# A change to a kernel

A Trainium2 kernel in raw Bass for eight cores. Each change is traced through the code before it is run; then its result is given, and at the end why.

## The inputs

The reference program's inputs, by name, type and shape, before any split over the cores:

~~~text
L0_attn_x: float32 [8, 512, 128]
L0_attn_w_qkv: float32 [384, 128]
L0_attn_w_proj: float32 [128, 128]
L0_attn_b_proj: float32 [128]
L0_ffn_Wr: float32 [128, 8]
L0_ffn_br: float32 [8]
L0_ffn_W1: float32 [8, 128, 128]
L0_ffn_b1: float32 [8, 128]
L0_ffn_W2: float32 [8, 128, 128]
L0_ffn_b2: float32 [8, 128]
L1_attn_Wq: float32 [128, 128]
L1_attn_bq: float32 [128]
L1_attn_Wk: float32 [128, 128]
L1_attn_bk: float32 [128]
L1_attn_Wv: float32 [128, 128]
L1_attn_bv: float32 [128]
L1_attn_Wo: float32 [128, 128]
L1_attn_bo: float32 [128]
L1_ffn_w_gate: float32 [352, 128]
L1_ffn_w_up: float32 [352, 128]
L1_ffn_w_down: float32 [128, 352]
~~~

## The kernel

This version passes the check below. Parts that the changes do not touch are left out, as marked.

~~~python
from contextlib import ExitStack
import concourse.bass as bass
from concourse import mybir
CORES = 8
P = 128
T, D = 512, 128
NT = T // P
H, DH = 16, 8
HG = 4
G = H // HG
E = 8
CAP = CORES * T // E
I = 352
IP = 384
IC = IP // P
BLOCK = 16
U = H * NT
LAG = 26
PVLAG = 2
LAST_LAG, LAST_PVLAG = 16, 8
HALF = T // 2
PAIR = 2
S_RING, RING = 2, 3
P_RING = 4
ROWS = 64
# ... lines 26 to 35 left out
EPS = 1e-5
# ... lines 37 to 41 left out
X = mybir.AxisListType.X
OWN, LAST = 0, CORES
UNITS = range(CORES + 1)
START = [n * U for n in range(CORES)] + [(CORES + 3) * U]
ATTENTION = [(at + 16 * g, (kind, g)) for g in range(G) for at, kind in ((15, "negsplit"), (19, "neg"))]
ATTENTION += [(at + 16 * (WITH * f + WITH - 1), (kind, f)) for f in range(G // WITH) for at, kind in (
# ... lines 48 to 54 stand in the diff
] + [(-33 + 7 * g, ("rows", g)) for g in range(G)]
PREPARE_BESIDE = [
    (-66, ("load",)), (-60, ("stats", 0)), (-58, ("ln", 0)), (-44, ("xT", 0)), (-36, ("q",)), (-32, ("qsplit",)),
    (-32, ("k",)), (-27, ("ksplit",)), (-14, ("xb",)), (-4, ("v",)),
# ... lines 59 to 66 left out
EXPERTS = [(130, ("gate",)), (132, ("xg",)), (138, ("maskT",)), (138, ("xgT",))]
EXPERTS += [(U * (2 + e // 4) + (12, 24, 44, 52)[e % 4], ("h", e)) for e in range(E)]
YSTEP = {(t, a): U * 4 + (12, 24, 44, 52)[2 * t + a] if t < 2 else (LAST - 1) * U + 101
         for t in range(NT) for a in range(2)}
EXPERTS += [(at, ("y", *n)) for n, at in YSTEP.items()]
# ... lines 72 to 89 stand in the diff
WARM = {
    OWN: [(-57, ("warm", 12, "consts")), (-23, ("warm", 16, "v"))],
    LAST - 1: [(99, ("warm", 5, "turned")), (112, ("warm", 4, "rstd2")), (114, ("warm", 3, "xn2")),
# ... lines 93 to 100 stand in the diff
def pieces_of(unit):
    if unit == OWN + 1:
        return sorted([(-START[unit] - 32, ("load",))] + ATTENTION + PREPARE_BESIDE[1:] + ROUTE_BESIDE,
                      key=lambda s: s[0])
    return ((ATTENTION_LAST if unit == LAST else ATTENTION)
            + (PREPARE_LAST + GATED if unit == LAST else PREPARE if unit == OWN else PREPARE_BESIDE)
            + ([] if unit == LAST else ROUTE_OWN if unit == OWN else ROUTE if unit == LAST - 1 else ROUTE_BESIDE)
            + (EXPERTS + LATER if unit == OWN else []) + (WEIGHTS if unit == LAST - 1 else []) + WARM.get(unit, []))
SCHEDULE = sorted(((START[unit] + at, piece, unit) for unit in UNITS for at, piece in pieces_of(unit)),
                  key=lambda s: s[0])
STEPS = range(SCHEDULE[0][0], SCHEDULE[-1][0] + 1)
# ... lines 112 to 118 stand in the diff
    for unit in UNITS:
        if 0 <= step - lag - START[unit] < U:
            return unit, step - lag - START[unit]
    return None
def turned_at(step):
    for unit in UNITS:
# ... lines 125 to 134 left out
    for unit in UNITS:
# ... lines 136 to 145 left out
def banks():
    of, turn, wide = {}, 0, 0
    for step in STEPS:
# ... lines 149 to 153 left out
        for piece, unit in AT_STEP[step]:
            if piece[0] in FILLING:
                if tile_at(step, 0):
                    of[piece, unit] = turn % RING
                    turn += 1
                elif turned_at(step):
                    of[piece, unit] = RING + wide % (BANKS - RING)
                    wide += 1
                else:
                    of[piece, unit] = wide % BANKS
# ... lines 164 to 170 stand in the diff
    if _piece[0] == "ln" and _last:
        XN_READER[_piece, _unit] = _last
    if _piece[0] == "xT":
# ... lines 174 to 189 left out
        if piece[0] not in ("proj", "logits") or tile_at(at, 0) is None:
# ... lines 191 to 201 left out
def ordinals():
    n, of = {}, {}
# ... lines 204 to 206 left out
    for step in STEPS:
# ... lines 208 to 213 left out
        for unit, block, cols in columns_at(step):
            if cols.stop == T:
                event("block", unit, block)
        for piece, unit in AT_STEP[step]:
# ... lines 218 to 226 left out
def upto(kind, *at):
    return ORDINAL[(kind,) + at] + 1
def times(piece, unit):
    return ORDINAL[("piece", piece), unit] + 1
def fills(piece, unit):
    return ORDINAL[("fill", BANK[piece, unit]), piece, unit] + 1
def two_layers(nc, x, wq0, wk0, wv0, wp0, bp0, wr, br, w1, b1, w2, b2,
               wq1, bq1, wk1, bk1, wv1, bv1, wo1, bo1, wg, wu, wd, earlier, out):
    with ExitStack() as ctx:
        def sb(name, shape, dt=F32):
            return ctx.enter_context(nc.sbuf_tensor(name, shape, dt))
        def sem(name):
            return ctx.enter_context(nc.semaphore(name))
        ident = sb("ident", [P, P])
        identb = sb("identb", [P, P], BF16)
        upto_here = sb("upto_here", [P, P], BF16)
        before = sb("before", [P, P], BF16)
        onesb = sb("onesb", [P, P], BF16)
        iota8 = sb("iota8", [P, NT, E], I32)
        power = sb("power", [P, NT])
# ... lines 247 to 252 left out
        wo = [sb(f"wo{l}", [P, P]) for l in range(2)]
        bo = [sb(f"bo{l}", [P, P]) for l in range(2)]
# ... lines 255 to 268 left out
        wamax, wscale, wrec = (sb(f"w{n}", [P, 3, IP // BLOCK]) for n in ("amax", "scale", "rec"))
# ... lines 270 to 282 left out
        oT = sb("oT", [P, T])
# ... lines 284 to 290 left out
        xb = [sb(f"xb{s}", [P, NT, D]) for s in range(2)]
        stats = sb("stats", [P, NT, 6])
        moments = sb("moments", [P, 4, NT, 2])
        var_eps = sb("var_eps", [P, 4, NT])
        rstd = sb("rstd", [P, 4, NT])
        xc = xq = sb("xc", [P, NT, D])
        xg = sb("xg", [P, NT, D])
        xgT = sb("xgT", [P, T])
        xn = sb("xn", [P, NT, D])
        xT = sb("xT", [P, T])
# ... lines 301 to 324 left out
        xamax, xscale, xrec = (sb(f"x{n}", [P, NT * D // BLOCK]) for n in ("amax", "scale", "rec"))
        free = prob[:].rearrange("p b h t -> p (b h t)")
        silu2, hm, y_out, hq = (free[:, at:at + n * w].rearrange("p (n w) -> p n w", n=n)
                                for at, n, w in ((0, NT, I), (NT * I, NT, I), (2 * NT * I, NT, D),
# ... lines 329 to 334 stand in the diff
        raw, wval, wmagic = (sb(name, [P, 3, IP])[:] for name in ("raw", "wval", "wmagic"))
        wgrid = wval
        def bank(name, *n):
            return ctx.enter_context(nc.psum_tensor(name, [P, *n, T], F32))
        ps_s = [bank(f"ps_s{n}", PAIR) for n in range(S_RING)]
        ps_pv = bank("ps_pv")
        ps_side = [bank(f"ps_ring{n}")[:] for n in range(RING)]
# ... lines 342 to 350 left out
        weights_in = [sem(f"weights_in{n}") for n in range(2)]
# ... lines 352 to 364 left out
        oT_ready = sem("oT_ready")
        stats_ready = sem("stats_ready")
# ... lines 367 to 374 left out
        copied = [sem(f"copied{n}") for n in range(BANKS)]
        var_ready = sem("var_ready")
        rstd_ready = [sem(f"rstd_ready{n}") for n in range(4)]
        xn_ready = [sem(f"xn_ready{n}") for n in range(4)]
# ... lines 379 to 381 left out
        xb_ready = sem("xb_ready")
        shifted_ready = sem("shifted_ready")
        expl_ready = sem("expl_ready")
        mask_ready = sem("mask_ready")
# ... lines 386 to 391 stand in the diff
        xq_ready = sem("xq_ready")
        tanh_ready = sem("tanh_ready")
# ... lines 394 to 400 left out
        hq_padded = sem("hq_padded")
        stored = sem("stored")
        SCALE = (float(DH) ** -0.5, float(D) ** -0.5)
# ... lines 404 to 406 left out
        loads = [[(dst[:], src) for dst, src in of] for of in (
# ... lines 408 to 428 left out
        def bcast(m, n):
            return m.unsqueeze(len(m.shape)).to_broadcast(list(m.shape) + [n])
        def blocks(m, d):
            return m.rearrange("p t (b k) -> p t b k", k=BLOCK)
        def wait_copied(engine, piece, unit):
            engine.wait_ge(copied[BANK[piece, unit]], fills(piece, unit))
        def wait_filled(engine, piece, unit):
            engine.wait_ge(filled[BANK[piece, unit]], fills(piece, unit))
# ... lines 437 to 456 left out
        def split_in_three(engine, op, part, src, rest, done, first=True):
# ... lines 458 to 467 left out
        def round_to_grid(engine, op, val, magic):
            op.tensor_tensor(val, val, magic, ALU.add)
            engine.drain()
            op.tensor_tensor(val, val, magic, ALU.subtract)
            engine.drain()
        def elementwise(engine, op, step, piece, unit):
# ... lines 474 to 477 left out
            if kind == "ln":
# ... lines 479 to 484 left out
                else:
# ... lines 486 to 488 left out
                    last = op.tensor_tensor(xn[:], xc[:], bcast(rstd[:, n, :], D), ALU.mult)
                last.then_inc(xn_ready[n], 1)
            if kind in ("qsplit", "ksplit"):
                j = "qk".index(kind[0])
                if unit == OWN:
                    engine.wait_ge(parts_ready[j], 1)
                    bank = BANK[(kind[0],), unit]
# ... lines 496 to 505 left out
            if kind == "xb":
                if unit == 0:
                    engine.wait_ge(bo_in, 16)
                if unit == LAST:
                    engine.wait_ge(weights_in[1], 16 * len(loads[1]))
                if unit >= 2:
                    wait_copied(engine, ("proj",), unit - 2)
                layer = layer_of(unit)
                op.tensor_tensor(xb[unit % 2][:], norm_of(layer, unit)[:],
                                 bo[layer][:].unsqueeze(1).to_broadcast([P, NT, D]), ALU.add)\
                  .then_inc(xb_ready, 1)
# ... lines 517 to 532 stand in the diff
                engine.wait_ge(hrec_ready, piece[1] + 1)
                op.tensor_tensor(blocks(hid[:, ts, :], I), blocks(hid[:, ts, :], I), bcast(hrec[:, ts, :], BLOCK),
                                 ALU.mult).then_inc(hv_ready, 1)
            if kind == "fmh":
                ts = slice(2 * piece[1], 2 * piece[1] + 2)
                engine.wait_ge(hm_ready, piece[1] + 1)
                round_to_grid(engine, op, hid[:, ts, :], hm[:, ts, :])
                for t in range(ts.start, ts.stop):
                    op.tensor_tensor(blocks(hq[:, t:t + 1, 0:I], I), blocks(hid[:, t:t + 1, :], I),
                                     bcast(hscale[:, t:t + 1, :], BLOCK), ALU.mult).then_inc(hq_ready[piece[1]], 1)
        block = ctx.enter_context(nc.Block())
        @block.sync
        def _(sp):
# ... lines 546 to 602 left out
            for a in range(2):
                wait_copied(sp, ("down", a), LAST)
                ts = slice(2 * a, 2 * a + 2)
# ... lines 606 to 608 left out
        def _(pool):
            gp = nc.gpsimd
# ... lines 611 to 617 left out
            def other_constants():
# ... lines 619 to 644 left out
                pool.drain()
                gp.memset(wval[:, 0, 0:1], 0.0).then_inc(raw_zeroed, 1)
            for step in STEPS:
                for piece, unit in AT_STEP[step]:
                    kind = piece[0]
                    if kind == "ln":
                        n = piece[1]
                        if (piece, unit) in XN_READER:
                            wait_copied(pool, *XN_READER[piece, unit])
                        pool.wait_ge(var_ready, upto("var", unit, n))
                        gp.tensor_scalar(var_eps[:, n, :], moments[:, n, :, 1], EPS, 0.0, ALU.add, ALU.add)
# ... lines 656 to 663 stand in the diff
                        pool.wait_ge(max_done, upto("pair", unit, last // PAIR - 1))
                        if upto("neg", unit, piece[1]) > 1:
                            wait_filled(pool, ("neg", piece[1] - 1 if piece[1] else G - 1), unit if piece[1] else unit - 1)
                        hs = slice(first // 8 % 2, first // 8 % 2 + of // 8)
                        neg = negmax[:, unit % 2, first:last].rearrange("p (h t a) -> p a h t", a=2, t=NT)
                        split_in_three(pool, gp, lambda n: negparts_by_part[:, n, :, hs], neg, negrest[:, :, hs],
                                       negparts_ready)
                    if kind == "place":
                        pool.wait_ge(weights_in[1], 16 * len(loads[1]))
                        for j in range(2):
# ... lines 674 to 679 stand in the diff
                          .then_inc(w_valued, 1)
                    if kind == "wround":
                        pool.wait_ge(w_magic, 1)
                        gp.tensor_tensor(wval, wval, wmagic, ALU.add)
                        pool.drain()
                        gp.tensor_tensor(wval, wval, wmagic, ALU.subtract)
                        pool.drain()
                        gp.tensor_tensor(blocks(wgrid, IP), blocks(wval, IP), bcast(wscale[:], BLOCK), ALU.mult)\
                          .then_inc(w_ready, 1)
                    if (piece, unit) == (("xb",), OWN):
                        pool.wait_ge(xn_ready[0], 1)
# ... lines 691 to 695 left out
        def _(act):
            sc = nc.scalar
# ... lines 698 to 702 left out
            for step in STEPS:
                at = turned_at(step)
                if at and at[1] % PAIR == 0:
                    for unit, u in ((at[0], at[1] + n) for n in range(PAIR)):
                        b, hh = turned_tile(unit, u)
                        bank = BANK[("turned", u), unit]
                        wait_filled(act, ("turned", u), unit)
                        if hh == 0 and upto("block", unit, b) > P_RING:
                            act.wait_ge(block_done, upto("block", unit, b) - P_RING)
                        sc.activation(prob[:, b % P_RING, hh, :], ps_side[bank], ACT.Exp).then_inc(copied[bank], 1)
                for piece, unit in AT_STEP[step]:
                    kind, side = piece[0], BANK.get((piece, unit), 0)
                    ps, ps_copied = ps_side[side], copied[side]
                    if kind == "rows" and unit == LAST:
                        send_rows(act, piece[1], unit, 1)
                    if kind == "neg":
                        wait_filled(act, piece, unit)
                        wait_sent(act, unit, piece[1])
# ... lines 721 to 727 stand in the diff
                    if kind in ("q", "k"):
                        layer, j = layer_of(unit), "qk".index(kind)
                        wait_filled(act, piece, unit)
                        scale = SCALE[layer] if j == 0 else 1.0
# ... lines 732 to 755 left out
                    if kind == "h":
                        e = piece[1]
                        if e == 0:
                            act.wait_ge(weights_in[0], 16 * len(loads[0]))
                        wait_filled(act, piece, unit)
                        sc.activation(hT[:, e, :], ps[:], ACT.Relu, bias=b1_sb[:, e:e + 1]).then_inc(ps_copied, 1)
                    if kind == "maskT":
                        act.wait_ge(raw_zeroed, 1)
                        wait_filled(act, piece, unit)
                        sc.activation(chosenT[0:E, :], ps[0:E, :], ACT.Copy)
                        sc.activation(otherT[0:E, :], ps[0:E, :], ACT.Copy, bias=1.0, scale=-1.0)\
# ... lines 767 to 773 stand in the diff
                    if kind == "wT":
                        n = piece[1]
                        wait_filled(act, piece, unit)
                        dst = wgu_T[:, n, 0:I] if n < 2 else wd_T[:].rearrange("p c k -> p (c k)")
                        sc.activation(dst, ps[:, 0:dst.shape[1]], ACT.Copy).then_inc(ps_copied, 1)
        @block.tensor
        def _(pe):
            te = nc.tensor
            pe.wait_ge(consts_ready, N_FIRST)
            def wait_side_free(step, piece, unit):
                wait_bank_free(pe, piece, unit)
                if BANK[piece, unit] >= RING and unit > OWN:
                    done = upto("pair", unit if unit == LAST and step > START[LAST] else LAST - 1, U // PAIR - 1)
                    pe.wait_ge(max_done, done)
# ... lines 788 to 795 stand in the diff
                for _ in range(n):
                    te.matmul(ps_pv[:], identb[:], zeros[:], start=True, stop=True)
            def event(name, unit):
                return {
# ... lines 800 to 813 stand in the diff
            for step in STEPS:
                at = tile_at(step, 0)
                if at and at[1] % PAIR == 0:
# ... lines 817 to 832 left out
                    warm = 2 if unit == OWN and u < LAG else 1 if unit == LAST and u < LAST_LAG else 0
                else:
                    scores, warm = [], 0
                at = turned_at(step)
                turned = at is not None and at[1] % PAIR == 0
# ... lines 838 to 844 left out
                for a in range(2):
                    if turned:
                        bank, rows = BANK[("turned", u + a), unit], slice(ROWS * a, ROWS * (a + 1))
# ... lines 848 to 856 left out
                for unit, b, cols in columns_at(step):
                    g, kt = b // NT, b % NT
                    if cols.start == 0:
                        if b == 0:
                            wait_copied(pe, ("v",), unit)
                        if kt == 0 and g % WITH == 0 and upto("o", unit, g // WITH) > 1:
                            pe.wait_ge(pv_read, upto("o", unit, g // WITH) - 1)
                        wait_copied(pe, ("turned", last_of(unit, b)), unit)
                    for hh in range(HG):
                        last = te.matmul(ps_pv[SQUARE * hh:SQUARE * (hh + 1), cols],
# ... lines 867 to 869 left out
                    if cols.stop == T:
                        last.then_inc(block_done, 1)
# ... lines 872 to 878 stand in the diff
                            wait_copied(pe, ("turned", U - 1), unit if step > START[unit] else unit - 1)
                        pe.wait_ge(*event(piece[2], unit))
                        keep_warm(piece[1])
                    if kind == "neg":
# ... lines 883 to 889 stand in the diff
                        for t in range(NT):
                            last = te.matmul(ps[:, P * t:P * (t + 1)], oT[:, P * t:P * (t + 1)], wo[layer][:],
                                             start=True, stop=True)
                        last.then_inc(ps_filled, 1)
                    if kind == "xT":
                        pe.wait_ge(xn_ready[piece[1]], times(piece, unit))
# ... lines 896 to 938 left out
                    if kind == "h":
                        e = piece[1]
                        te.matmul(ps[:], w1_sb[:, e, :], xgT[:], start=True, stop=False)
                        te.matmul(ps[:], elsewhere[:, e, :], otherT[:], start=False, stop=True)\
                          .then_inc(ps_filled, 1)
                    if kind == "y":
                        t, a = piece[1:]
                        tokens = slice(P * t, P * (t + 1))
                        if a == 0:
                            te.matmul(ps[:, 0:D], chosenT[:, tokens], b2_sb[:], start=True, stop=False)
                        for e in range(4 * a, 4 * a + 4):
                            last = te.matmul(ps[:, 0:D], hT[:, e, tokens], w2_sb[:, e, :], start=(a == 1 and e == 4),
# ... lines 951 to 958 stand in the diff
                                  start=True, stop=True).then_inc(ps_filled, 1)
                    if kind == "hqT":
                        t = piece[1]
                        pe.wait_ge(hq_ready[t // 2], t % 2 + 1)
                        pe.wait_ge(hq_padded, 1)
                        for c in range(IC):
                            last = te.transpose(ps[:, P * c:P * (c + 1)], hq[:, t, P * c:P * (c + 1)], ident[:])
                        last.then_inc(ps_filled, 1)
                    if kind == "down":
# ... lines 968 to 972 left out
                        last.then_inc(ps_filled, 1)
                    if kind == "wT":
                        n = piece[1]
                        pe.wait_ge(w_ready, 1)
                        for c in range(IC):
                            rows = P if n == 2 else min(P, I - P * c)
                            last = te.transpose(ps[:, P * c:P * c + rows], wgrid[0:rows, n, P * c:P * (c + 1)],
                                                ident[0:rows, 0:rows])
                        last.then_inc(ps_filled, 1)
        @block.vector
        def _(dve):
# ... lines 984 to 996 stand in the diff
                return lowered(rec)
            def magic_of(magic, val):
                ve.tensor_scalar(magic.bitcast(U32), val.bitcast(U32), 0x7F800000, None, ALU.bitwise_and)
                dve.drain()
                return ve.tensor_scalar(magic, magic, 1.0, 1.5 * 2.0 ** 22, ALU.max, ALU.mult)
# ... lines 1002 to 1005 left out
            for step in STEPS:
# ... lines 1007 to 1012 left out
                for at, piece, unit in vector_reads_at(step):
                    kind, side, slot = piece[0], BANK.get((piece, unit), 0), unit % 2
                    ps, ps_copied = ps_side[side], copied[side]
# ... lines 1016 to 1042 left out
                    if kind == "osum":
                        dve.wait_ge(pv_read, upto("o", unit, piece[1]))
                        ve.reciprocal(rsum[:], pv_turned[:, :, WITH * DH:WITH * (DH + 1)]).then_inc(rsum_ready, 1)
                    if kind == "oscale":
                        f = piece[1]
                        dve.wait_ge(rsum_ready, upto("o", unit, f))
                        values = slice(WITH * DH * f, WITH * DH * (f + 1))
                        ve.tensor_tensor(o_sb[:, :, values].rearrange("p b (n d) -> p b n d", n=WITH),
                                         pv_turned[:, :, 0:WITH * DH].rearrange("p b (n d) -> p b n d", n=WITH),
                                         bcast(rsum[:], DH), ALU.mult).then_inc(o_scaled, 1)
# ... lines 1053 to 1059 stand in the diff
                        ve.tensor_tensor(after[:], ps[:].rearrange("p (t d) -> p t d", t=NT), xb[slot][:], ALU.add)\
                          .then_inc(ps_copied, 1)
                    if kind == "v" and unit == LAST:
                        wait_filled(dve, piece, unit)
                        bias = bv1_sb[:].rearrange("p (h j) -> p h j", j=DH).unsqueeze(1)
                        ve.tensor_tensor(vx[slot][:, :, :, 0:DH], ps[:].rearrange("p (t h j) -> p t h j", t=NT, j=DH),
                                         bias.to_broadcast([P, NT, H, DH]), ALU.add).then_inc(ps_copied, 1)
                    if kind == "logits":
                        if unit == OWN:
                            dve.wait_ge(weights_in[0], 16 * len(loads[0]))
# ... lines 1070 to 1130 left out
                    if kind == "gated":
                        t, a = piece[1:]
                        wait_filled(dve, ("y", t, a), unit)
                        ps, ps_copied = ps_side[BANK[("y", t, a), unit]], copied[BANK[("y", t, a), unit]]
                        if a == 0:
                            ve.tensor_scalar(routed[:, t, :], ps[:, 0:D], gate[:, t:t + 1], None, ALU.mult)\
                              .then_inc(ps_copied, 1)
                        else:
                            dve.drain()
# ... lines 1140 to 1153 stand in the diff
                        ve.scalar_tensor_tensor(out=silu2[:, t, :], in0=silu2[:, t, :], scalar=1.0,
                                                in1=ps[:, 0:I], op0=ALU.add, op1=ALU.mult).then_inc(ps_copied, 1)
                    if kind == "hid":
                        t = piece[1]
# ... lines 1158 to 1164 stand in the diff
                        a = piece[1]
                        ts = slice(2 * a, 2 * a + 2)
                    if kind == "hmax":
                        for t in range(ts.start, ts.stop):
                            wait_copied(dve, ("up", t), unit)
                        maxima(hamax[:, ts, :], blocks(hid[:, ts, :], I)).then_inc(hamax_ready, 1)
                    if kind == "hscale":
                        dve.wait_ge(hamax_ready, a + 1)
                        scale_of(hscale[:, ts, :], hamax[:, ts, :]).then_inc(hscale_ready, 1)
                    if kind == "hrec":
                        dve.wait_ge(hscale_ready, a + 1)
                        ve.reciprocal(hrec[:, ts, :], hscale[:, ts, :]).then_inc(hinverse_ready, 1)
                    if kind == "hlow":
                        dve.wait_ge(hinverse_ready, a + 1)
                        lowered(hrec[:, ts, :]).then_inc(hrec_ready, 1)
                    if kind == "hmagic":
                        dve.wait_ge(hv_ready, a + 1)
# ... lines 1182 to 1187 stand in the diff
                    if kind == "wscale":
                        dve.wait_ge(raw_in, 16 * (len(raw_loads) + 1))
                        maxima(wamax[:], blocks(raw, IP))
                        scales(wamax[:], wscale[:], wrec[:]).then_inc(w_scaled, 1)
                    if kind == "wmagic":
                        dve.wait_ge(w_valued, 1)
                        magic_of(wmagic, wval).then_inc(w_magic, 1)
                    if kind == "place":
                        dve.wait_ge(biases_in, 16 * len(bias_loads))
                        ve.tensor_scalar(bq1s[:], bqk1[:, 0:1], SCALE[1], None, ALU.mult).then_inc(bias_scaled, 1)
# ... lines 1198 to 1226 left out
    for core in range(CORES):
# ... lines 1228 to 1237 left out
~~~

## The check

Each version is built for the chip and then run in the instruction-level simulator with its race detector on. The run must end, and the outputs must be finite and agree with the reference within bounds. A version can fail by a data race, a semaphore race, a deadlock, NaN or inf, wrong values, a read of memory that it has not written, or a refusal by the build. The simulator fills memory that was never written with NaN and refuses most reads of bytes that still belong to an earlier tile.

## Change 1, to the kernel above

~~~diff
--- before.py
+++ after.py
@@ -48,7 +48,7 @@
     (44, "o"), (46, "osum"), (48, "oscale"))] + [(98, ("oback",)), (100, ("proj",))]
 ATTENTION_LAST = [(at + 8 * q, (kind, q)) for q in range(H // PAIR) for at, kind in ((7, "negsplit"), (11, "neg"))]
 ATTENTION_LAST += [(at + 26 * f, (kind, f)) for f in range(G // WITH) for at, kind in (
-    (56, "o"), (58, "osum"), (60, "oscale"))] + [(88, ("oback",)), (90, ("proj",))]
+    (56, "o"), (58, "osum"), (60, "oscale"))] + [(84, ("open",)), (88, ("oback",)), (90, ("proj",)), (91, ("rest",))]
 PREPARE = [
     (-72, ("load",)), (-60, ("stats", 0)), (-58, ("ln", 0)), (-52, ("xT", 0)), (-48, ("q",)), (-45, ("qsplit",)),
     (-43, ("k",)), (-40, ("ksplit",)), (-24, ("v",)), (-57, ("xb",)),
@@ -72,18 +72,20 @@
 EXPERTS += [(at + (13 if n[0] > 1 else 3), ("gated", *n)) for n, at in YSTEP.items()]
 PREPARE_LAST = [
     (-60, ("count",)), (-59, ("x2",)), (-43, ("stats", 1)), (-42, ("ln", 1)), (-38, ("xT", 1)), (-36, ("k",)),
-    (-35, ("q",)), (-34, ("qsplit",)), (-34, ("ksplit",)), (-31, ("v",)), (-30, ("xb",)),
+    (-35, ("q",)), (-34, ("qsplit",)), (-34, ("ksplit",)), (-31, ("v",)), (-30, ("xb",)), (-32, ("xbc",)),
 ] + [(-33, ("rows", g)) for g in range(G)] + [(-46, ("zeros",))]
 GATED = [
-    (97, ("stats", 3)), (98, ("ln", 3)), (99, ("xmax",)), (100, ("fqx",)), (101, ("fmx",)), (110, ("xqT",)),
-    (112, ("silu", 0)), (112, ("up", 0)), (113, ("silu", 1)), (113, ("up", 1)), (114, ("hid", 0)), (115, ("hid", 1)),
+    (92, ("square",)), (93, ("factors",)),
+    (92, ("xmax", 0)), (93, ("fqx", 0)), (94, ("fmx", 0)), (95, ("xmax", 1)), (96, ("fqx", 1)), (97, ("fmx", 1)),
+    (110, ("xqT", 0)), (111, ("silu", 0)), (111, ("up", 0)), (112, ("silu", 1)), (112, ("up", 1)), (113, ("xqT", 1)),
+    (114, ("hid", 0)), (115, ("hid", 1)),
     (116, ("hmax", 0)), (117, ("silu", 2)), (117, ("up", 2)), (118, ("hscale", 0)), (119, ("silu", 3)),
     (119, ("up", 3)), (120, ("hrec", 0)), (121, ("hid", 2)), (122, ("hlow", 0)), (123, ("fqh", 0)), (124, ("hid", 3)),
     (125, ("hmax", 1)), (126, ("hmagic", 0)), (127, ("fmh", 0)), (128, ("hscale", 1)), (129, ("hrec", 1)),
     (130, ("hlow", 1)), (131, ("fqh", 1)), (132, ("hmagic", 1)), (133, ("fmh", 1)), (134, ("hqT", 0)),
     (135, ("hqT", 1)), (137, ("hqT", 2)), (138, ("hqT", 3)), (139, ("down", 0)), (140, ("down", 1)),
 ]
-WEIGHTS = [(65, ("wscale",)), (67, ("wval",)), (78, ("wmagic",)), (80, ("wround",)), (103, ("wT", 0)), (118, ("wT", 1)),
+WEIGHTS = [(82, ("centre",)), (65, ("wscale",)), (67, ("wval",)), (78, ("wmagic",)), (80, ("wround",)), (103, ("wT", 0)), (118, ("wT", 1)),
            (122, ("wT", 2))]
 LATER = [(22, ("loads", 0)), (38, ("loads", 1)), (U + 6, ("biases", 0)), (2 * U + 6, ("biases", 1)),
          (3 * U + 6, ("biases", 2)), (4 * U + 6, ("biases", 3)), (5 * U + 6, ("raw",)), (5 * U + 40, ("place",))]
@@ -93,8 +95,7 @@
                (118, ("warm", 5, "logits"))],
     LAST: [(-59, ("warm", 7, "count")), (-43, ("warm", 5, "stats1")), (-39, ("warm", 4, "rstd1")),
            (-32, ("warm", 8, "first_q")), (-29, ("warm", 6, "first_v")),
-           (89, ("warm", 5, "turned")), (97, ("warm", 5, "summed")), (98, ("warm", 5, "var3")),
-           (98, ("warm", 5, "rstd3")), (101, ("warm", 5, "xrec")), (102, ("warm", 7, "xm")), (111, ("warm", 3, "xq")),
+           (94, ("warm", 5, "xrec0")), (95, ("warm", 7, "xm0")),
            (120, ("warm", 5, "hamax0")), (123, ("warm", 5, "hrec0")), (125, ("warm", 5, "hamax1")),
            (130, ("warm", 5, "hrec1")), (131, ("warm", 5, "hv1")), (133, ("warm", 5, "hm1"))],
 }
@@ -112,7 +113,7 @@
 AT_STEP = {step: [] for step in STEPS}
 for _at, _piece, _unit in SCHEDULE:
     AT_STEP[_at].append((_piece, _unit))
-FILLING = ("neg", "proj", "xT", "q", "k", "v", "logits", "count", "maskT", "xgT", "h", "y", "xqT",
+FILLING = ("neg", "proj", "rest", "xT", "q", "k", "v", "logits", "count", "maskT", "xgT", "h", "y", "xqT",
            "silu", "up", "hqT", "down", "wT")
 BANKS = RING + S_RING * PAIR
 def tile_at(step, lag):
@@ -164,7 +165,7 @@
                     wide += 1
     return of
 BANK = banks()
-SOURCE = {("h", 0): ("xgT",), ("y", 0, 0): ("h", E - 1), ("silu", 0): ("xqT",), ("down", 0): ("hqT", 1),
+SOURCE = {("h", 0): ("xgT",), ("y", 0, 0): ("h", E - 1), ("silu", 0): ("xqT", 0), ("silu", 2): ("xqT", 1), ("down", 0): ("hqT", 1),
           ("down", 1): ("hqT", NT - 1), ("logits",): ("xT", 2)}
 XN_READER, _last = {}, None
 for _, _piece, _unit in SCHEDULE:
@@ -329,6 +330,14 @@
                                                  (2 * NT * I + T, NT, IP)))
         hid, hqT = (hidden[:, at:at + n * w].rearrange("p (n w) -> p n w", n=n)
                     for at, n, w in ((0, NT, I), (NT * I, NT, IP)))
+        wo_c = sb("wo_c", [P, P])
+        bo_c = sb("bo_c", [P, P])
+        means_in = sb("means_in", [P, 2, 6])
+        means = sb("means", [P, 2, 2])
+        xbc = sb("xbc", [P, NT, D])
+        sumsq = sb("sumsq", [P, NT])
+        half_rstd = sb("half_rstd", [P, NT])
+        half_square = sb("half_square", [P, NT])
         hamax, hscale, hrec = (sb(f"h{n}", [P, NT, I // BLOCK]) for n in ("amax", "scale", "rec"))
         xv = hidden[:, 0:T].rearrange("p (t d) -> p t d", t=NT)
         xm = hm.rearrange("p n w -> p (n w)")[:, 0:T].rearrange("p (t d) -> p t d", t=NT)
@@ -386,6 +395,11 @@
         tally_ready = sem("tally_ready")
         gate_ready = sem("gate_ready")
         xg_ready = sem("xg_ready")
+        centred = sem("centred")
+        xbc_ready = sem("xbc_ready")
+        squared = sem("squared")
+        half_rstd_ready = sem("half_rstd_ready")
+        factors_ready = sem("factors_ready")
         xrec_ready = sem("xrec_ready")
         xv_ready = sem("xv_ready")
         xm_ready = sem("xm_ready")
@@ -517,16 +531,23 @@
             if kind == "xg":
                 engine.wait_ge(gate_ready, 1)
                 op.tensor_tensor(xg[:], xn[:], bcast(gate[:], D), ALU.mult).then_inc(xg_ready, 1)
+            if kind in ("fqx", "fmx"):
+                a = piece[1]
+                ts, of = slice(2 * a, 2 * a + 2), slice(16 * a, 16 * (a + 1))
             if kind == "fqx":
-                engine.wait_ge(xrec_ready, 1)
-                op.tensor_tensor(blocks(xv[:], D), blocks(xn[:], D),
-                                 bcast(xrec[:].rearrange("p (t b) -> p t b", t=NT), BLOCK), ALU.mult)\
-                  .then_inc(xv_ready, 1)
+                bank = BANK[("proj",), unit]
+                engine.wait_ge(xrec_ready, a + 1)
+                if a:
+                    engine.wait_ge(squared, 1)
+                op.tensor_tensor(blocks(xv[:, ts, :], D),
+                                 blocks(ps_side[bank].rearrange("p (t d) -> p t d", t=NT)[:, ts, :], D),
+                                 bcast(xrec[:, of].rearrange("p (t b) -> p t b", t=2), BLOCK), ALU.mult)\
+                  .then_inc(copied[bank] if a else xv_ready, 1)
             if kind == "fmx":
-                engine.wait_ge(xm_ready, 1)
-                round_to_grid(engine, op, xv[:], xm[:])
-                op.tensor_tensor(blocks(xq[:], D), blocks(xv[:], D),
-                                 bcast(xscale[:].rearrange("p (t b) -> p t b", t=NT), BLOCK), ALU.mult)\
+                engine.wait_ge(xm_ready, a + 1)
+                round_to_grid(engine, op, xv[:, ts, :], xm[:, ts, :])
+                op.tensor_tensor(blocks(xq[:, ts, :], D), blocks(xv[:, ts, :], D),
+                                 bcast(xscale[:, of].rearrange("p (t b) -> p t b", t=2), BLOCK), ALU.mult)\
                   .then_inc(xq_ready, 1)
             if kind == "fqh":
                 ts = slice(2 * piece[1], 2 * piece[1] + 2)
@@ -656,8 +677,6 @@
                         pool.drain()
                         gp.tensor_tensor(rstd[:, n, :], var_eps[:, n, :], power[:], ALU.pow)\
                           .then_inc(rstd_ready[n], 1)
-                        if n == 3:
-                            gp.memset(hq[:, :, I:IP], 0.0).then_inc(hq_padded, 1)
                     if kind == "negsplit":
                         of = 8 if unit == LAST else 16
                         first, last = of * piece[1], of * (piece[1] + 1)
@@ -674,6 +693,25 @@
                             for g in range(G):
                                 last = gp.tensor_copy(wqk[1][j][:, 32 * g:32 * (g + 1)], by_group(wqk_in[1][j], g))
                         last.then_inc(placed[1], 1)
+                    if kind == "xbc":
+                        pool.wait_ge(centred, 3)
+                        pool.wait_ge(var_ready, upto("var", LAST, 1))
+                        gp.tensor_tensor(xbc[:], x2[:], bcast(moments[:, 1, :, 0], D), ALU.subtract)
+                        pool.drain()
+                        gp.tensor_tensor(xbc[:], xbc[:], bo_c[:].unsqueeze(1).to_broadcast([P, NT, D]), ALU.add)\
+                          .then_inc(xbc_ready, 1)
+                    if kind == "factors":
+                        pool.wait_ge(squared, 1)
+                        gp.tensor_scalar(var_eps[:, 3, :], sumsq[:], 1.0 / D, EPS, ALU.mult, ALU.add)
+                        pool.drain()
+                        gp.tensor_tensor(rstd[:, 3, :], var_eps[:, 3, :], power[:], ALU.pow)
+                        pool.drain()
+                        gp.tensor_scalar(half_rstd[:], rstd[:, 3, :], 0.5, 0.0, ALU.mult, ALU.add)\
+                          .then_inc(half_rstd_ready, 1)
+                        pool.drain()
+                        gp.tensor_tensor(half_square[:], half_rstd[:], rstd[:, 3, :], ALU.mult)\
+                          .then_inc(factors_ready, 1)
+                        gp.memset(hq[:, :, I:IP], 0.0).then_inc(hq_padded, 1)
                     if kind == "wval":
                         pool.wait_ge(w_scaled, 1)
                         gp.tensor_tensor(blocks(wval, IP), blocks(raw, IP), bcast(wrec[:], BLOCK), ALU.mult)\
@@ -721,7 +759,22 @@
                         sent = slice(32 * (piece[1] % 2), 32 * (piece[1] % 2 + 1)) if unit == LAST else slice(0, 64)
                         sc.activation(negT[sent, :], ps[sent, 0:P // 2].bitcast(BF16), ACT.Copy)\
                           .then_inc(ps_copied, 1)
-                    if kind in ("xT", "xgT", "xqT"):
+                    if kind == "xqT":
+                        tokens = slice(HALF * piece[1], HALF * (piece[1] + 1))
+                        wait_filled(act, piece, unit)
+                        sc.activation(xT[:, tokens], ps[:, tokens], ACT.Copy).then_inc(ps_copied, 1)
+                    if kind == "square":
+                        bank = BANK[("proj",), unit]
+                        wait_filled(act, ("proj",), unit)
+                        for t in range(NT):
+                            last = sc.activation(xg[:, t, :], ps_side[bank][:, P * t:P * (t + 1)], ACT.Square,
+                                                 accum_out=sumsq[:, t:t + 1])
+                        last.then_inc(squared, 1)
+                        wait_filled(act, ("rest",), unit)
+                        bank = BANK[("rest",), unit]
+                        sc.activation(x3[:].rearrange("p t d -> p (t d)"), ps_side[bank][:], ACT.Copy)\
+                          .then_inc(copied[bank], 1)
+                    if kind in ("xT", "xgT"):
                         dst = xgT if kind == "xgT" else xT_routed if piece == ("xT", 2) else xT
                         wait_filled(act, piece, unit)
                         sc.activation(dst[:], ps[:], ACT.Copy).then_inc(ps_copied, 1)
@@ -767,7 +820,10 @@
                           .then_inc(ps_copied, 1)
                     if kind == "silu":
                         wait_filled(act, piece, unit)
-                        sc.activation(silu2[:, piece[1], :], ps[:, 0:I], ACT.Tanh, scale=0.5).then_inc(tanh_ready, 1)
+                        if piece[1] == 0:
+                            act.wait_ge(half_rstd_ready, 1)
+                        sc.activation(silu2[:, piece[1], :], ps[:, 0:I], ACT.Tanh,
+                                      scale=half_rstd[:, piece[1]:piece[1] + 1]).then_inc(tanh_ready, 1)
                     if kind == "hqT":
                         wait_filled(act, piece, unit)
                         sc.activation(hqT[:, piece[1], :], ps[:, 0:IP], ACT.Copy).then_inc(ps_copied, 1)
@@ -788,8 +844,8 @@
                 source = ("xT", layer_of(unit)) if piece[0] in ("q", "k", "v") else SOURCE.get(piece)
                 if source and BANK[source, unit] != BANK[piece, unit]:
                     wait_copied(pe, source, unit)
-            def turn(ps, ps_filled, src):
-                for t in range(NT):
+            def turn(ps, ps_filled, src, tiles=range(NT)):
+                for t in tiles:
                     last = te.transpose(ps[:, P * t:P * (t + 1)], src(t), ident[:])
                 last.then_inc(ps_filled, 1)
             def keep_warm(n):
@@ -800,14 +856,13 @@
                     "consts": (consts_ready, N_FIRST),
                     "turned": (pv_read, upto("o", unit, G // WITH - 1)),
                     "v": (qkv_weights_in, 16 * len(qkv_loads)), "xn2": (xn_ready[2], LAST),
-                    "rstd1": (rstd_ready[1], 1), "rstd2": (rstd_ready[2], LAST), "rstd3": (rstd_ready[3], 1),
+                    "rstd1": (rstd_ready[1], 1), "rstd2": (rstd_ready[2], LAST),
                     "first_q": (parts_ready[0], 3 * LAST + 1),
                     "first_v": (copied[BANK[("v",), LAST]], fills(("v",), LAST)),
-                    "stats1": (stats_ready, upto("var", LAST, 1)), "var3": (var_ready, upto("var", LAST, 3)),
+                    "stats1": (stats_ready, upto("var", LAST, 1)),
                     "logits": (copied[BANK[("logits",), LAST - 1]], fills(("logits",), LAST - 1)),
                     "count": (copied[BANK[("count",), LAST]], fills(("count",), LAST)),
-                    "summed": (copied[BANK[("proj",), LAST]], fills(("proj",), LAST)),
-                    "xrec": (xrec_ready, 1), "xm": (xm_ready, 1), "xq": (xq_ready, 1),
+                    "xrec0": (xrec_ready, 1), "xm0": (xm_ready, 1),
                     "hamax0": (hamax_ready, 1), "hamax1": (hamax_ready, 2),
                     "hrec0": (hrec_ready, 1), "hrec1": (hrec_ready, 2), "hv1": (hv_ready, 2), "hm1": (hm_ready, 2),
                 }[name]
@@ -872,7 +927,7 @@
                 for piece, unit in AT_STEP[step]:
                     kind, side, layer = piece[0], BANK.get((piece, unit), 0), layer_of(unit)
                     ps, ps_filled = ps_side[side], filled[side]
-                    if kind in FILLING:
+                    if kind in FILLING and (piece, unit) not in ((("proj",), LAST), (("rest",), LAST)):
                         wait_side_free(step, piece, unit)
                     if kind == "warm":
                         if unit > OWN:
@@ -883,7 +938,20 @@
                         pe.wait_ge(negparts_ready, 3 * upto("neg", unit, piece[1]))
                         te.transpose(ps[:, 0:P // 2].bitcast(BF16),
                                      negparts[:], identb[:]).then_inc(ps_filled, 1)
-                    if kind == "proj":
+                    if kind == "open":
+                        for of, ready, src in ((("proj",), (xbc_ready, 1), xbc),
+                                               (("rest",), (xb_ready, unit + 1), xb[unit % 2])):
+                            wait_side_free(step, of, unit)
+                            pe.wait_ge(*ready)
+                            te.matmul(ps_side[BANK[of, unit]][:], ident[:], src[:].rearrange("p t d -> p (t d)"),
+                                      start=True, stop=False)
+                    if kind in ("proj", "rest") and unit == LAST:
+                        pe.wait_ge(oT_ready, unit + 1)
+                        for t in range(NT):
+                            last = te.matmul(ps[:, P * t:P * (t + 1)], oT[:, P * t:P * (t + 1)],
+                                             (wo_c if kind == "proj" else wo[1])[:], start=False, stop=(t == NT - 1))
+                        last.then_inc(ps_filled, 1)
+                    elif kind == "proj":
                         if unit == 0:
                             pe.wait_ge(weights_in[0], 16 * len(loads[0]))
                         pe.wait_ge(oT_ready, unit + 1)
@@ -951,8 +1019,8 @@
                                              stop=(e == 4 * a + 3))
                         last.then_inc(ps_filled, 1)
                     if kind == "xqT":
-                        pe.wait_ge(xq_ready, 1)
-                        turn(ps, ps_filled, lambda t: xq[:, t, :])
+                        pe.wait_ge(xq_ready, piece[1] + 1)
+                        turn(ps, ps_filled, lambda t: xq[:, t, :], range(2 * piece[1], 2 * piece[1] + 2))
                     if kind in ("silu", "up"):
                         t = piece[1]
                         te.matmul(ps[:, 0:I], xT[:, P * t:P * (t + 1)], wgu_T[:, int(kind == "up"), 0:I],
@@ -984,13 +1052,13 @@
             ve = nc.vector
             def maxima(amax, src):
                 return ve.tensor_reduce(amax, src, X, ALU.max, apply_absolute_value=True)
-            def scale_of(scale, amax):
-                return ve.tensor_scalar(scale, amax, 1.0 / 6.0, 1e-12, ALU.mult, ALU.max)
+            def scale_of(scale, amax, least=1e-12):
+                return ve.tensor_scalar(scale, amax, 1.0 / 6.0, least, ALU.mult, ALU.max)
             def lowered(rec):
                 return ve.tensor_scalar(rec, rec, 1.0 - 2.0 ** -24, None, ALU.mult)
-            def scales(amax, scale, rec):
+            def scales(amax, scale, rec, least=1e-12):
                 dve.drain()
-                scale_of(scale, amax)
+                scale_of(scale, amax, least)
                 dve.drain()
                 ve.reciprocal(rec, scale)
                 dve.drain()
@@ -1053,7 +1121,7 @@
                     if kind == "oback":
                         dve.wait_ge(o_scaled, upto("o", unit, G // WITH - 1))
                         ve.transpose(oT[:], o_sb[:].rearrange("p b j -> p (b j)")).then_inc(oT_ready, 1)
-                    if kind == "proj":
+                    if kind == "proj" and unit != LAST:
                         wait_filled(dve, piece, unit)
                         dve.wait_ge(xb_ready, unit + 1)
                         after = x1_own if unit == OWN else x1
@@ -1140,14 +1208,33 @@
                             ve.scalar_tensor_tensor(out=routed[:, t, :], in0=ps[:, 0:D], scalar=gate[:, t:t + 1],
                                                     in1=routed[:, t, :], op0=ALU.mult, op1=ALU.add)\
                               .then_inc(ps_copied, 1)
+                    if kind == "centre":
+                        dve.wait_ge(weights_in[1], 16 * len(loads[1]))
+                        for n, of in enumerate((wo[1], bo[1])):
+                            last = ve.bn_stats(means_in[:, n, :], of[:])
+                        last.then_inc(centred, 1)
+                        dve.wait_ge(centred, 1)
+                        for n in range(2):
+                            last = ve.bn_aggr(means[:, n, :], means_in[:, n, :])
+                        last.then_inc(centred, 1)
+                        dve.wait_ge(centred, 2)
+                        for n, (to, of) in enumerate(((wo_c, wo[1]), (bo_c, bo[1]))):
+                            last = ve.tensor_scalar(to[:], of[:], means[:, n, 0:1], None, ALU.subtract)
+                        last.then_inc(centred, 1)
+                    if kind in ("xmax", "fqx", "fmx"):
+                        ts, of = slice(2 * piece[1], 2 * piece[1] + 2), slice(16 * piece[1], 16 * (piece[1] + 1))
                     if kind == "xmax":
-                        dve.wait_ge(xn_ready[3], 1)
-                        maxima(xamax[:], xn[:].rearrange("p t (b k) -> p (t b) k", k=BLOCK))
+                        wait_filled(dve, ("proj",), unit)
+                        maxima(xamax[:, of], ps_side[BANK[("proj",), unit]]
+                               .rearrange("p (b k) -> p b k", k=BLOCK)[:, of, :])
                     if kind == "fqx":
-                        scales(xamax[:], xscale[:], xrec[:]).then_inc(xrec_ready, 1)
+                        scales(xamax[:, of], xscale[:, of], xrec[:, of], 1e-12 * EPS ** 0.5).then_inc(xrec_ready, 1)
                     if kind == "fmx":
-                        dve.wait_ge(xv_ready, 1)
-                        magic_of(xm[:], xv[:]).then_inc(xm_ready, 1)
+                        if piece[1]:
+                            wait_copied(dve, ("proj",), unit)
+                        else:
+                            dve.wait_ge(xv_ready, 1)
+                        magic_of(xm[:, ts, :], xv[:, ts, :]).then_inc(xm_ready, 1)
                     if kind == "silu":
                         t = piece[1]
                         dve.wait_ge(tanh_ready, t + 1)
@@ -1158,7 +1245,9 @@
                         wait_copied(dve, ("silu", t), unit)
                         wait_filled(dve, ("up", t), unit)
                         up_bank = BANK[("up", t), unit]
-                        ve.scalar_tensor_tensor(out=hid[:, t, :], in0=silu2[:, t, :], scalar=0.5,
+                        if t == 0:
+                            dve.wait_ge(factors_ready, 1)
+                        ve.scalar_tensor_tensor(out=hid[:, t, :], in0=silu2[:, t, :], scalar=half_square[:, t:t + 1],
                                                 in1=ps_side[up_bank][:, 0:I], op0=ALU.mult, op1=ALU.mult)\
                           .then_inc(copied[up_bank], 1)
                     if kind in ("hmax", "hscale", "hrec", "hlow", "hmagic"):
@@ -1182,6 +1271,8 @@
                         magic_of(hm[:, ts, :], hid[:, ts, :]).then_inc(hm_ready, 1)
                     if kind == "down":
                         wait_filled(dve, piece, unit)
+                        if piece[1] == 0:
+                            wait_copied(dve, ("rest",), unit)
                         ts = slice(2 * piece[1], 2 * piece[1] + 2)
                         ve.tensor_tensor(y_out[:, ts, :], ps[:, 0:2 * D].rearrange("p (t d) -> p t d", t=2),
                                          x3[:, ts, :], ALU.add).then_inc(ps_copied, 1)
~~~

### Trace

1. Hunks in order.
 - Schedule: LAST gains open (84) and rest (91). xbc is at -32. stats/ln 3 go. square, factors and halved xmax/fqx/fmx run at 92-97, and xqT is split. centre is at unit 7, step 82.
 - WARM drops seven entries of LAST and gains xrec0 and xm0. FILLING gains rest. SOURCE is re-keyed.
 - New SBUF: wo_c, bo_c, means_in, means, xbc, sumsq, half_rstd, half_square. There are five new semaphores.
 - Elementwise fqx/fmx run on halves, with fqx reading the proj bank.
 - Pool: the hq memset moves; xbc and factors are added.
 - ACT: xqT halves, square, the x3 copy, tanh with scale `half_rstd`.
 - PE: turn takes tiles; events; open; accumulating proj/rest; xqT halves.
 - DVE: centre, xmax from PSUM, a floor for scales, hid scalar `half_square`, down waits on rest.

2. Is the bank assigned at 90 free at 84? `banks()` gives proj and rest consecutive slots at 794 and 795 (START[8] = 11·64 = 704), while open runs at 788. LAST's last neg is at 67 and its turned tiles end at 63+16 = 79. Unit 7's last fills are at 448+122 = 570. So no fill stands between 788 and 794. Open calls `wait_side_free(step, of, unit)` itself, and for a bank above RING this also waits for the last `max_done` pair. The later call is skipped by the `not in` test. The slot is free.

3. Does accumulation hold? Open writes 512 fp32 columns, one bank, with `start=True`. The Trainium skill on PSUM says this clears and sets the bits for the whole bank on the quadrants written, all four here. The proj matmuls t=0..3 then use `start=False` and add on columns 0-127 up to 384-511. Rest lives in a different bank, so its start does not clear proj's bits. Warm matmuls use ps_pv. Each of proj and rest increments `filled` once, on the last matmul; open increments nothing. That matches `fills`, which counts one per piece.

4. Arithmetic. `wo_c` subtracts a mean per partition over the output columns. With oT as stationary operand, that removes the mean of o@wo. `xbc` = x2 − moments[:,1,:,0] + bo_c, so the bank holds centred x3. Square sums four 128-column tiles; factors forms sumsq/128 + EPS and raises it with `power`, giving rstd. Unnormalised quantising only scales each row, with the floor scaled by EPS**0.5. Tanh takes 0.5·r·g; silu gives (tanh+1)·g; hid multiplies by 0.5·r²·u, giving silu(rg)·ru. The formula is consistent.

5. Centre on DVE: it waits for weights_in[1]. bn_stats twice, inc to 1, wait 1; bn_aggr twice, inc to 2, wait 2; subtract twice, inc to 3. Each phase is gated, and the VectorE queue is strict FIFO. Pool's xbc at 672 waits `centred` 3 and var_ready for LAST stats 1, with a drain between its two writes of xbc. Centre is at 530, so no cycle forms. Open waits `xbc_ready` 1 and `xb_ready` 9; both pieces are scheduled around 672-674.

6. Halved tail. xamax has 32 columns; `of` is 0:16 then 16:32, and two tiles of 128 over blocks of 16 give 16. xrec_ready goes 1, 2; fqx waits a+1. fqx 0 increments xv_ready to 1, and fmx 0 on DVE waits for it. fqx 1 increments copied[proj bank], and fmx 1 on DVE waits for that. xm_ready and xq_ready go 1, 2 and are waited at a+1. `squared` before fqx 1 ensures that copied[bank] also covers ACT's reading, so a later refill cannot overtake it.

7. Which engine runs fqx? GpSimd cannot read PSUM, so this decides legality. The lines that call `elementwise` are left out. It evidently has two callers' forms, and pool waits `xn_ready[0]` made elsewhere. A Pool caller would already have waited `squared` in factors (93, listed ahead of fqx), so the added wait has a use chiefly on DVE. This does not prove the engine; it stays a risk.

8. Square on ACT and xmax on DVE both start on `filled` of the proj bank, and fqx 0 reads it too with no `squared` wait. Nothing orders these reads on one bank and the same quadrants. The Trainium skill on PSUM says even ScalarE-read against VectorE-read collides on silicon. So on the chip this is a hazard. For bytes, no write is involved: ACT writes xg and sumsq, DVE writes xamax. A detector that pairs accesses with at least one write finds nothing; one that models bank collisions would report it. The printed lines do not tell which, so this is the largest open point.

9. Scratch and aliases. xg: its last PE readers filled xgT, and ACT waited on that fill before copying. hm, silu2 and hq lie in prob: xm is written after proj is filled, and that matmul follows every PV matmul on PE; the hq memset follows `squared`, which follows the same fill. xv shares bytes with hid tile 0 and part of tile 1; hid 0 comes after silu and xqT on filled banks, thus after fmx has read xv. x3's earlier readers, if it shares bytes, precede oT_ready on DVE or reach PE through xn_ready; its declaration is left out. `down` waits for copied of rest.

10. xqT halves: ACT writes columns 0:256 then 256:512. silu 0 waits on xqT 0, silu 2 on xqT 1, by SOURCE; equal banks are covered by the bank wait. PE reading tokens 0:256 does not meet the second write. Both fills have their own copied increment.

11. Factors: a drain stands between half_rstd and half_square; tanh 0 waits half_rstd_ready, hid 0 waits factors_ready. ACT's square then waits for rest, which PE issues at 91 before the warm on `xrec0` at 94. No circular wait. The hq memset still increments hq_padded once.

12. Removed events: stats 3, ln 3 and the warms for var3, rstd3, summed, xrec, xm and xq leave together; no printed wait on xn_ready[3] remains. New SBUF is roughly 3.3 KiB a partition; the total cannot be formed.

13. Weighing: accumulation, counts and maths close. The riskiest access is the shared read of the proj bank by ACT and DVE, for which no line gives an order; as a read pair it changes no bytes, and the later refill is closed by `engine.wait_ge(squared, 1)`. The hidden engine choice for fqx comes second. The forecast is that the version will pass, with a bank conflict the likeliest failure.

Verdict before the run: it passes the check (chance of passing: 69 in 100).

### Result

The version failed with a data race.

~~~text
PsumBankConflict: PSUM bank conflict (core 0): Activation READ(ps_ring1) and the earlier DVE READ(ps_ring1) both use PSUM bank 6, partitions 0-31, and nothing orders them: the earlier instruction is DVE instruction #613 and engine Activation is only synchronized with DVE instructions through #612.
Prior Instruction I-8306 : DVE TensorReduce wait:S[filled1]>=229 out=[dt.float32@xamax_set:[[32, 128], [1, 16]]] in=[dt.float32@ps_ring1_set:[[512, 128], [16, 16], [1, 16]]] op=AluOpType.max axis=AxisListType.X apply_absolute_value=True 
Current Instruction I-3359 : ACT Activation wait:S[filled1]>=229 out=[dt.float32@xg_set:[[512, 128], [1, 128]], dt.float32@sumsq_set:[[4, 128], [1, 1]]] in=[dt.float32@ps_ring1_set:[[512, 128], [1, 128]], 0, 1, 0] func=ActivationFunctionType.Square 
~~~

## Trying a fix

Step 8 found this fault. `ps_ring1` in bank 6 is the proj bank: DVE's TensorReduce is `xmax` and the ACT Square is `square`, both waiting only for `filled1` at 229. Making `xmax` wait for `squared` orders every vector read of it, the one in `fqx` 0 included.

~~~diff
--- before.py
+++ after.py
@@ -1226,4 +1226,5 @@
                     if kind == "xmax":
                         wait_filled(dve, ("proj",), unit)
+                        dve.wait_ge(squared, 1)
                         maxima(xamax[:, of], ps_side[BANK[("proj",), unit]]
                                .rearrange("p (b k) -> p b k", k=BLOCK)[:, of, :])
~~~

The four Square activations finish before DVE's first read of the proj bank, and `fqx` follows `xmax` through `xrec_ready`. ACT's `squared` needs only the proj fill, so the wait closes no cycle, and it adds no increment. The bank of rest is read by ACT alone. What remains is a second fault that the first hid: the left-out declaration of `x3`, the numerics of the unnormalised quantising, or a later bank pair in the gated tail. Chance of passing: 82 in 100.

The patched version passed the check.

The run confirms that one wait in `xmax` removes the conflict and that it hid no second fault that the check reports; the patched version was not run on a chip. It cures the fault, since any two reads of this bank by different engines need an order, and every DVE read of it now follows the four Square activations. It gives up the overlap of `square` with `xmax` 0. Running `square` last instead would mean dropping the `squared` wait in `fqx` 1, which would close a cycle.

## Why change 1 failed

The Trainium skill's PSUM page gives the rule: two engines on one bank and quadrant collide, "reads against reads included", and the check enforces it. Before the change, the printed reader of LAST's proj bank was DVE's addition alone, so the fill was the only order needed. On a chip overlapping reads would raise `PSUM_COLLISION` (status 1004) with mostly wrong data. This kernel on a chip: not run.

The trace in hindsight. Step 8 found the very pair and named both models of the detector, without choosing one; the run shows that the check reports a pair of reads. The error is in step 13, which discounted the pair with "as a read pair it changes no bytes" and forecast a pass, although the PSUM page measured wrong data from colliding reads. Its remark that `engine.wait_ge(squared, 1)` closes the later refill is true, but that wait left both `xmax` halves and `fqx` 0 unordered with `square`.

Step 7 left the engine of `fqx` as a risk. The patched version keeps the same PSUM operand in `fqx` and passed, and GpSimd cannot access PSUM, so `fqx` is not issued on Pool there.

Step 9's reason that `hid` 0 comes after `fmx` has read `xv` covers only the first half. In the printed lines the fills of `silu` 0 and `up` 0 wait for `xqT` 0 and stand before `xqT` 1 on PE, while `xv` of the second half shares bytes with `hid` tile 0. The order after `fmx` 1 rests on left-out lines; the check reported no fault there.

Step 12's size is off: 512 + 512 + 48 + 16 + 2048 + 3·16 = 3184 bytes, about 3.1 KiB, with no effect on the result.

To carry over. When a change lets two engines access one PSUM bank and quadrant, as when ScalarE and VectorE both read one matmul result, look for a wait that orders the two accesses with each other, whichever columns they touch; a shared `filled` wait orders each only after TensorE, and two reads still conflict.
